# A change to a kernel

A Trainium2 kernel in raw Bass. Each change is traced through the code before it is run; then its result is given, and at the end why.

## The inputs

From the reference program:

~~~python
kernel_name = 'mk_flamingo_gated_d1_seqx_r4_1efb4c'
~~~

The reference program's inputs, by name, type and shape:

~~~text
x: float32 [8, 256, 512]
ctx_512: float32 [8, 256, 128]
g_xattn: float32 [1]
g_ffn: float32 [1]
L0_xattn_q_norm_w: float32 [512]
L0_xattn_k_norm_w: float32 [128]
L0_xattn_w_out: float32 [512, 512]
L0_ffn_A: float32 [64, 16, 512]
L0_ffn_B: float32 [64, 512, 16]
L0_ffn_W: float32 [512, 512]
L0_ffn_bias: float32 [512]
~~~

## The kernel

This version passes the check below. Parts that the changes do not touch are left out, as marked.

~~~python
import numpy as np
import concourse.bass as bass
from concourse import mybir
from contextlib import ExitStack
F32 = mybir.dt.float32
F32R = mybir.dt.float32r
BF16 = mybir.dt.bfloat16
ALU = mybir.AluOpType
ACT = mybir.ActivationFunctionType
AX = mybir.AxisListType
P = 128
BATCHES, SEQ, DIM = 8, 256, 512
TILES = SEQ // P
# ... lines 14 to 17 left out
CHUNKS = DIM // P
ADAPTERS, RANK, TOPK = 64, 16, 4
PER_CHUNK = P // RANK
ROUTES = ADAPTERS // PER_CHUNK
EPS = 1e-5
SCALE = HD ** -0.5
NEG = -1e30
LOWEST = -3.0e38
SHIFT_ROW = 3 * HD
CONST_COLS = {}
_at = 0
for _name, _n in (("ident", P), ("spread_sum", P), ("pick", 2 * HD), ("mask", 2 * P), ("cos", TILES * HD),
                  ("sin", TILES * HD), ("expand", ROUTES * P)):
    CONST_COLS[_name] = (_at, _at + _n)
    _at += _n
N_CONST = _at
# ... lines 34 to 40 stand in the diff
    u += [("A", "st", n) for n in range(4)]
# ... lines 42 to 48 stand in the diff
def bank_of(kind, n):
    return PLACE[(kind, n)] % BANKS
def held_before(kind, n, here, before):
    at = PLACE[(kind, n)]
    for k in range(at - 1, -1, -1):
        if k % BANKS == at % BANKS and UNITS[k][0] in here:
            return (*UNITS[k], 0)
    for k in range(len(UNITS) - 1, -1, -1):
        if k % BANKS == at % BANKS and UNITS[k][0] in before:
            return (*UNITS[k], 1)
    return None
def build(nc, a):
    ctx = ExitStack()
    with ctx:
        def sb(name, shape, dt=F32):
            return ctx.enter_context(nc.sbuf_tensor(name, [P, *shape], dt))
        def sem(name):
            return ctx.enter_context(nc.semaphore(name))
# ... lines 67 to 72 left out
        u_hi = nc.alloc_sbuf_tensor_at("u_hi", [P, ROUTES, SEQ], F32R, offset=arena + half)
        u_lo = nc.alloc_sbuf_tensor_at("u_lo", [P, ROUTES, SEQ], F32R, offset=arena + 2 * half)
        squares = probs1[:, :, :, :].rearrange("p g k c -> p (g k c)")[:, 0:ROUTES * SEQ].rearrange(
            "p (j t) -> p j t", j=ROUTES)
        expand_f = probs1[:, :, :, :].rearrange("p g k c -> p (g k c)")[:, 0:ROUTES * P]
        w_shape = {"o": (CHUNKS, DIM), "a": (CHUNKS, ADAPTERS * RANK), "w": (CHUNKS, DIM), "b": (ROUTES, DIM)}
# ... lines 79 to 82 left out
        x_out = sb("x_out", [TILES, DIM])
# ... lines 84 to 90 left out
        ident, spread_sum, pick, mask = (const[:, slice(*CONST_COLS[k])]
# ... lines 92 to 96 left out
        gates = sb("gates", [2])
# ... lines 98 to 111 left out
        q_stack = sb("q_stack", [HEADS, SEQ], F32R)
        k_stack = sb("k_stack", [KV, SEQ], F32R)
# ... lines 114 to 116 left out
        yT_hi = sb("yT_hi", [CHUNKS, SEQ], F32R)
        yT_lo = sb("yT_lo", [CHUNKS, SEQ], F32R)
        vecs = sb("vecs", [ROUTES, SEQ])
        q_hi, q_lo = vecs[:, 0:CHUNKS, :], vecs[:, CHUNKS:ROUTES, :]
        k_hi, k_lo = roped[:, 0, 0:SEQ], roped[:, 0, SEQ:2 * SEQ]
        spread = sb("spread", [ROUTES, SEQ], BF16)
        ssqT = sb("ssqT", [SEQ])
# ... lines 124 to 128 left out
        chosenT = sb("chosenT", [SEQ], BF16)
        v_hi = sb("v_hi", [SEQ], F32R)
        v_lo = sb("v_lo", [SEQ], F32R)
# ... lines 132 to 134 left out
        stage = [x_out[:, :, :].rearrange("p a b -> p (a b)"),
# ... lines 136 to 138 left out
                 *(probs1[:, g, :, :].rearrange("p k c -> p (k c)") for g in range(1, KV)),
                 x_res[:, :, :].rearrange("p a b -> p (a b)")]
        banks = [ctx.enter_context(nc.psum_tensor(f"bank{k}", [P, 512], F32)) for k in range(BANKS)]
        acc = [ctx.enter_context(nc.psum_tensor(f"acc{t}", [P, 512], F32)) for t in range(TILES)]
        def bank(kind, n):
            return banks[bank_of(kind, n)]
        PER = dict(
            x_loaded=16, ctx_loaded=16, values_loaded=16, res_loaded=16, stacked0=96, stacked1=96, stacked2=96, stacked3=96, shift_stacked=32,
            x_out_free=32,
# ... lines 148 to 156 stand in the diff
                "w_lo_by_pool", "w_lo_by_dve", *(f"w{s}_loaded" for s in range(len(stage))), "tables", "gated", "constants", "expand_ready", "fills", "exponents")
        S = {k: sem(k) for k in (*PER, *ONCE)}
        def wait(eng, name, batch, done=None):
            eng.wait_ge(S[name], PER[name] * batch + (PER[name] if done is None else done))
        def settled_wait(eng, name, batch, done=None):
            value = PER[name] * batch + (PER[name] if done is None else done)
            if not isinstance(batch, int):
                value = eng.compute_val(value)
                eng.wait_ge(S[name], 1)
            eng.wait_ge(S[name], value)
        def split_lo(eng, c):
            s = c % len(stage)
            eng.wait_ge(S["w_hi_done"], c + 1)
            ins = eng.tensor_tensor(w_part(w_lo, c), stage[s], w_part(w_hi, c).bitcast(F32), ALU.subtract)
# ... lines 171 to 174 left out
        def wait_split(eng, c):
            if c == X_OUT_LAST:
                eng.wait_ge(S["x_out_free"], 32)
            elif c in LO_BY_POOL:
                eng.wait_ge(S["w_lo_by_pool"], LO_BY_POOL.index(c) + 1)
            else:
                eng.wait_ge(S["w_lo_by_dve"], LO_BY_DVE.index(c) + 1)
        def wait_all_split(eng):
            eng.wait_ge(S["x_out_free"], 32)
            eng.wait_ge(S["w_lo_by_pool"], len(LO_BY_POOL) - 1)
            eng.wait_ge(S["w_lo_by_dve"], len(LO_BY_DVE))
        READ = {"yT": lambda n: ("yT_lo_ready", n + 1), "scores": lambda n: ("maxed", 2 * n + 2),
                "vecs": lambda n: ("vecs_ready", n + 1), "ssq": lambda n: ("ssqT_ready", 1),
                "maxT": lambda n: ("minus_ready", 1), "normT": lambda n: ("norms_taken", 1),
# ... lines 189 to 195 stand in the diff
            g, t, pair = u // 4, u // 2 % 2, u % 2
            return (GROUP * g + 2 * pair, GROUP * g + 2 * pair + 1), t
        def tile_of(u):
            return (u, 0, 0) if u < KV else ((u - KV) // 2, 1 - (u - KV) % 2, 1)
        def chain(eng, name, batch):
            count = [0]
            def did(ins, last=False):
                count[0] += 1
                assert count[0] <= PER[name]
# ... lines 205 to 210 left out
        def run(eng, step):
            step(-1, "NX", "")
            step(0, "ANX", "N")
# ... lines 214 to 220 left out
        def _(sp):
            def load_x(n):
                sp.dma_start(x_next[:, :, :], a["x"][n].rearrange("(t p) c -> p t c", p=P)
                             ).then_inc(S["x_loaded"], 16)
                sp.dma_start(ctx_next[:, :, :], a["ctx"][n].rearrange("(t p) c -> p t c", p=P)
                             ).then_inc(S["ctx_loaded"], 16)
            def load_values(b):
                sp.dma_start(values[:, :, :], a["ctx"][b].rearrange("(t p) c -> p t c", p=P)
                             ).then_inc(S["values_loaded"], 16)
            def load_res(b):
                sp.dma_start(x_res[:, :, :], a["x"][b].rearrange("(t p) c -> p t c", p=P)
                             ).then_inc(S["res_loaded"], 16)
            def step(i, here, before):
                if here == "NX":
                    load_x(0)
                    sp.dma_start(trig, a["const"][:, CONST_COLS["cos"][0]:CONST_COLS["sin"][1]]
                                 ).then_inc(S["trig_loaded"], 16)
                    sp.dma_start(qw_b, a["qw"].broadcast_to([P, DIM])).then_inc(S["vectors_loaded"], 16)
                    sp.dma_start(kw_b, a["kw"].broadcast_to([P, CTX])).then_inc(S["vectors_loaded"], 16)
                    sp.dma_start(const[:, :], a["const"][:, 0:N_KEPT]).then_inc(S["const_loaded"], 16)
                    sp.dma_start(gates[:, 0:1], a["g_x"].broadcast_to([P, 1])).then_inc(S["gates_loaded"], 16)
                    sp.dma_start(gates[:, 1:2], a["g_f"].broadcast_to([P, 1])).then_inc(S["gates_loaded"], 16)
                    sp.dma_start(gated_bias[:, :], a["bias"].broadcast_to([P, DIM])).then_inc(S["gates_loaded"], 16)
                    sp.dma_start(expand_f, a["const"][:, slice(*CONST_COLS["expand"])]
                                 ).then_inc(S["expand_loaded"], 16)
                if "A" in here:
                    if "A" in before:
                        wait(sp, "pv_done", i - 1)
                    load_values(i)
                    if "F" in here:
                        wait(sp, "biased", i - 1)
                        wait(sp, "y_ready", i - 1)
                    if here != "ANX":
                        load_res(i)
                    wait(sp, "minus_ready", i)
                    for t in range(TILES):
                        sp.dma_start(q_stack[SHIFT_ROW:SHIFT_ROW + 1, :, t * P:(t + 1) * P].bitcast(F32),
                                     minus_max[t * HEADS:(t + 1) * HEADS, :]).then_inc(S["shift_stacked"], 16)
                    if here == "ANX":
                        wait_split(sp, 7)
                        load_res(i)
                if "X" in here:
# ... lines 263 to 269 stand in the diff
                            to = slice(part * HD, (part + 1) * HD)
                            sp.dma_start(q_stack[to, g * GROUP:(g + 1) * GROUP, :].bitcast(F32), qs[rows]
                                         ).then_inc(S[f"stacked{g}"], 16)
                            sp.dma_start(k_stack[to, g, :].bitcast(F32), ks[rows]).then_inc(S[f"stacked{g}"], 16)
                if "F" in here:
                    for t in range(TILES):
                        wait(sp, "out_ready", i - 1, t + 1)
                        sp.dma_start(a["out"][i - 1][t * P:(t + 1) * P, :], x_out[:, t, :]
                                     ).then_inc(S["x_out_free"], 16)
            run(sp, step)
            wait(sp, "x_out_free", BATCHES)
        @block.tensor
        def _(pe):
            def step(i, here, before):
                def take(kind, n, implied=None):
# ... lines 285 to 287 left out
                        name, count = READ[k](m)
                        if name != implied:
                            wait(pe, name, i + AHEAD[stage_] - ago, count)
                    return bank(kind, n)
                def products(out, terms, name, first=True, last=True):
                    for k, (l, r) in enumerate(terms):
                        ins = nc.tensor.matmul(out, l, r, start=(first and k == 0),
                                               stop=(last and k == len(terms) - 1), skip_group_check=True)
                    if name:
# ... lines 297 to 303 stand in the diff
                    ins.then_inc(S["yT_done"], 1)
                def scores(u):
                    heads, t = heads_of(u)
                    if u % GROUP == 0:
                        wait(pe, f"stacked{heads[0] // GROUP}", i)
                    ps = take("scores", u)
                    for k, h in enumerate(heads):
                        ins = nc.tensor.matmul(ps[:, k * SEQ:(k + 1) * SEQ],
                                               q_stack[0:SHIFT_ROW, h, t * P:(t + 1) * P],
                                               k_stack[0:SHIFT_ROW, h // GROUP, :], start=True, stop=True)
                    ins.then_inc(S["scores_done"], 1)
                def adapter_vecs(v):
                    if v == 0:
                        wait(pe, "yT_hi_ready", f)
                    ps = take("vecs", v)
                    for k in range(2):
                        cols = slice((2 * v + k) * P, (2 * v + k + 1) * P)
                        terms = [(w[:, c, cols], y[:, c, :]) for w, y in
                                 ((w_hi["a"], yT_hi), (w_lo["a"], yT_hi), (w_hi["a"], yT_lo)) for c in range(CHUNKS)]
                        out = ps[:, k * SEQ:(k + 1) * SEQ]
                        products(out, terms[:2 * CHUNKS], None, last=False)
                        if v == 0 and k == 0:
                            wait(pe, "yT_lo_ready", f)
                        products(out, terms[2 * CHUNKS:], "vecs_done" if k else None, first=False)
                def squared_norms():
                    wait(pe, "squared", f)
                    ps = take("ssq", 0)
                    for parity in range(2):
                        for q in range(4):
                            ins = nc.tensor.matmul(ps[q * HD:(q + 1) * HD, 0:SEQ],
# ... lines 334 to 338 left out
                    wait(pe, "ssqT_ready", f)
                    ps = take("normT", 0)
                    for t in range(TILES):
                        ins = nc.tensor.transpose(ps[:, t * P:(t + 1) * P], ssqT[:, t * P:(t + 1) * P], ident)
                    ins.then_inc(S["normT_done"], 1)
                def maxima_transposed():
                    wait(pe, "maxed", i)
                    ps = take("maxT", 0)
                    nc.tensor.transpose(ps[0:TILES * HEADS, 0:P], maxima[:, :], ident).then_inc(S["maxT_done"], 1)
                def base(t, start, end):
                    if start == end:
                        return
                    toks = slice(t * P, (t + 1) * P)
                    terms = [(y[:, c, toks], w[:, c, :]) for y, w in
                             ((yT_hi, w_hi["w"]), (yT_lo, w_hi["w"]), (yT_hi, w_lo["w"])) for c in range(CHUNKS)]
                    products(acc[t][:, :], terms[start:end], None, first=(start == 0), last=False)
                def scores_T(u):
                    if u == 0:
                        wait(pe, "shift_stacked", i)
                    ps = take("st", u)
                    g, kb, t = tile_of(u)
                    nc.tensor.matmul(ps[:, :], k_stack[0:SHIFT_ROW + 1, g, kb * P:(kb + 1) * P],
                                     q_stack[0:SHIFT_ROW + 1, g * GROUP:(g + 1) * GROUP, t * P:(t + 1) * P],
                                     start=True, stop=True).then_inc(S["st_done"], 1)
# ... lines 363 to 368 left out
                def mask_spread(v):
# ... lines 370 to 372 left out
                    for k in range(2):
                        ins = nc.tensor.matmul(ps[:, k * SEQ:(k + 1) * SEQ], expand[:, 2 * v + k, :], chosenT[:, :],
                                               start=True, stop=True)
                    ins.then_inc(S["spread_done"], 1)
                def attend(u):
# ... lines 378 to 383 left out
                    ps = take("pv", u)
# ... lines 385 to 391 left out
                def chosen_sum():
                    if not A:
                        ps = take("vsum", 0)
                        for j in range(ROUTES):
                            if j % 2 == 0:
                                wait(pe, "picked", f, j // 2 + 1)
                            ins = nc.tensor.matmul(ps[:, 0:SEQ], spread_sum, vecs[:, j, :], start=(j == 0),
# ... lines 399 to 401 left out
                    wait(pe, "vsum_ready", f)
                    ps = take("vsum", 0)
                    nc.tensor.matmul(ps[:, 0:SEQ], spread_sum, ssqT[:, :], start=True, stop=True
                                     ).then_inc(S["vsum_done"], 1)
                def qk_transposed(u):
# ... lines 407 to 410 left out
                    ps = take("qkT", u)
                    for c in range(CHUNKS if u < TILES else TILES):
                        src = roped[:, u, c * P:(c + 1) * P] if u < TILES else k_rope[:, c, :]
                        ins = nc.tensor.transpose(ps[:, c * P:(c + 1) * P], src, ident)
                    ins.then_inc(S["qkT_done"], 1)
                def project(t):
                    wait(pe, "o_hi_ready", i, t + 1)
                    ps = take("proj", t)
                    terms = [(o[:, t, c * P:(c + 1) * P], w[:, c, :]) for o, w in
                             ((o_hi, w_hi["o"]), (o_hi, w_lo["o"]), (o_lo, w_hi["o"])) for c in range(CHUNKS)]
# ... lines 421 to 445 stand in the diff
                            scores(4 * v + k)
                    if F:
                        adapter_vecs(v)
                if F:
                    base(0, 0, 4)
                if A:
                    maxima_transposed()
                if F:
                    squared_norms()
                    base(0, 4, 12 if A else 6)
                    norms_transposed()
                    base(0, 12 if A else 6, 12)
                    base(1, 0, 3)
                if A:
                    for u in range(4):
                        scores_T(u)
                if F:
                    base(1, 3, 5 if A else 3)
                    mask_transposed()
                if A:
                    for u in range(4, 6):
                        scores_T(u)
                if F:
# ... lines 469 to 475 stand in the diff
                if N and not F:
                    for u in range(3):
                        qk_transposed(u)
                if A:
                    attend(0)
                    attend(1)
                if N and F:
                    for u in range(3):
                        qk_transposed(u)
                if A:
                    attend(2)
# ... lines 487 to 492 stand in the diff
                    project(0)
                    project(1)
                if here == "ANX":
                    wait_all_split(pe)
# ... lines 497 to 503 stand in the diff
            def load_weights(c):
                s = c % len(stage)
                if c >= len(stage):
                    wait_split(act, c - len(stage))
                nc.scalar.dma_start(stage[s], a["weights"][c]).then_inc(S[f"w{s}_loaded"], 16)
            def split_hi(c):
                act.wait_ge(S[f"w{c % len(stage)}_loaded"], 16 * (c // len(stage) + 1))
                nc.scalar.copy(w_part(w_hi, c), stage[c % len(stage)]).then_inc(S["w_hi_done"], 1)
            def step(i, here, before):
                f, n = i - 1, i + 1
                def exponentials(u):
# ... lines 515 to 517 left out
                    nc.scalar.activation(to, bank("st", u)[:, :], ACT.Exp).then_inc(S["exp_done"], 1)
                def quotient_hi(t):
                    wait(act, "quotient_ready", i, t + 1)
                    nc.scalar.copy(o_hi[:, t, :], scratch[:, 1, :]).then_inc(S["o_hi_ready"], 1)
# ... lines 522 to 526 left out
                        split_hi(c)
                if here == "ANX":
                    act.wait_ge(S["expand_loaded"], 16)
                    nc.scalar.copy(expand[:, :, :].rearrange("p j c -> p (j c)"), expand_f
                                   ).then_inc(S["expand_ready"], 1)
                    act.wait_ge(S["gates_loaded"], 48)
                    nc.scalar.activation(gates[:, :], gates[:, :], ACT.Tanh).then_inc(S["gated"], 1)
                    for c in range(3, len(stage)):
                        split_hi(c)
                    wait(act, "stacked3", i)
# ... lines 537 to 547 stand in the diff
                        nc.scalar.activation(squares[:, 2 * v:2 * v + 2, :], ps, ACT.Square).then_inc(S["squared"], 1)
                        if v == 0 and "A" in here:
                            for g in range(KV):
                                wait(act, f"stacked{g}", i)
                        nc.scalar.copy(vecs[:, 2 * v:2 * v + 2, :], ps).then_inc(S["vecs_ready"], 1)
                if "A" in here:
                    wait(act, "maxT_done", i)
                    nc.scalar.mul(minus_max[0:TILES * HEADS, :].bitcast(F32R), bank("maxT", 0)[0:TILES * HEADS, 0:P],
                                  -1.0).then_inc(S["minus_ready"], 1)
# ... lines 557 to 559 left out
                if "F" in here:
                    wait(act, "ssq_done", f)
                    nc.scalar.copy(ssqT[:, :], bank("ssq", 0)[:, 0:SEQ]).then_inc(S["ssqT_ready"], 1)
# ... lines 563 to 565 left out
                if "F" in here:
                    wait(act, "maskT_done", f)
                    nc.scalar.copy(chosenT[:, :], bank("maskT", 0)[:, :].bitcast(BF16)[:, 0:SEQ]
# ... lines 569 to 574 left out
                        exponentials(u)
                if "F" in here:
                    for v in range(4):
                        wait(act, "spread_done", f, v + 1)
                        nc.scalar.copy(spread[:, 2 * v:2 * v + 2, :],
                                       bank("spread", v)[:, :].rearrange("p (k t) -> p k t", k=2)
                                       ).then_inc(S["spread_ready"], 1)
                if "A" in here:
                    for u in range(6, 12):
# ... lines 584 to 599 stand in the diff
                    wait(act, "vsum_done", f)
# ... lines 601 to 606 stand in the diff
            def tables():
                cos, sin = (trig[:, k * TILES * HD:(k + 1) * TILES * HD] for k in range(2))
                todo = []
                for heads, w, to_cos, to_sin in ((HEADS, qw_b, q_cos, q_sin), (KV, kw_b, k_cos, k_sin)):
                    hd = HD // 2
                    for t in range(TILES):
                        at = lambda ap, s: ap.rearrange("p (h s d) -> p h s d", h=heads, s=2)[:, :, s, :]
                        wide = lambda ap, s: ap[:, t * HD + s * hd:t * HD + (s + 1) * hd].unsqueeze(1).broadcast_to(
                            [P, heads, hd])
# ... lines 616 to 618 left out
                for out, l, r in todo:
                    dve.tensor_tensor(out, l, r, ALU.mult).then_inc(S["tables"], 1)
                return len(todo)
            def statistics(n):
# ... lines 623 to 634 left out
                did(dve.tensor_scalar(rms[:, 0, :], aggr[:, :, 1], HD * (1.0 + EPS), HD * EPS * EPS,
                                      ALU.mult, ALU.add))
                did(dve.tensor_tensor(rms[:, 1, :], k_aggr[:, :, 0], k_aggr[:, :, 0], ALU.mult))
                settle()
                dve.scalar_tensor_tensor(out=rms[:, 1, :], in0=k_aggr[:, :, 1], scalar=EPS, in1=rms[:, 1, :],
                                         op0=ALU.add, op1=ALU.add).then_inc(S["rms_ready"], 1)
            normed, product = scratch[:, 0, :], scratch[:, 1, :]
            def rotate_queries(n, t, part, after):
                out = roped[:, t, :].rearrange("p (n g d) -> p g n d", n=GROUP, g=KV)
                heads = lambda ap: ap.rearrange("p (g n d) -> p g n d", g=KV, n=GROUP)
                if part == 0:
                    if t == 0:
                        wait(dve, "rooted", n)
                    dve.tensor_scalar(normed, x_next[:, t, :], aggr[:, t, 0:1], rms[:, 0, t:t + 1],
                                      ALU.subtract, ALU.mult).then_inc(S["q_step"], 1)
                    wait(dve, "q_step", n, 4 * t + 1)
                    for s in range(2):
                        dve.tensor_tensor(halves(product, s), halves(normed, 1 - s), halves(q_sin[:, t, :], s),
                                          ALU.mult).then_inc(S["q_step"], 1)
                else:
# ... lines 655 to 657 left out
                    dve.tensor_tensor(out, heads(normed), heads(q_cos[:, t, :]), ALU.mult).then_inc(S["q_step"], 1)
                    wait(dve, "q_step", n, 4 * t + 4)
                    dve.tensor_tensor(out, out, heads(product), ALU.add).then_inc(S["q_roped"], 1)
            def rotate_keys(n):
                did, settle = chain(dve, "k_step", n)
                for t in range(TILES):
                    did(dve.tensor_scalar(k_norm[:, t, :], ctx_next[:, t, :], rms[:, 1, t:t + 1], None, ALU.mult))
# ... lines 665 to 667 left out
                did(dve.tensor_tensor(flat(k_rope), flat(k_norm), flat(k_cos), ALU.mult))
                wait(dve, "q_roped", n)
                for s in range(2):
                    did(dve.tensor_tensor(swap(product[:, 0:TILES * CTX], s), swap(flat(k_norm), 1 - s),
                                          swap(flat(k_sin), s), ALU.mult))
                settle()
                dve.tensor_tensor(flat(k_rope), flat(k_rope), product[:, 0:TILES * CTX], ALU.add
                                  ).then_inc(S["k_roped"], 1)
            def maxima_of(b, units):
                for u in units:
                    (heads, t), ps = heads_of(u), bank("scores", u)
# ... lines 679 to 681 left out
                    for k, h in enumerate(heads):
                        keys = (t + 1) * P
                        slot = probs0[:, u % 4, k * SEQ:k * SEQ + keys]
                        dve.tensor_tensor_reduce(slot, ps[:, k * SEQ:k * SEQ + keys],
                                                 mask[:, 2 * P - keys:2 * P], 1.0, LOWEST, ALU.add, ALU.max,
                                                 maxima[:, t * HEADS + h:t * HEADS + h + 1]).then_inc(S["maxed"], 1)
            def route(f):
                did, settle = chain(dve, "route_step", f)
                wait(dve, "normT_done", f)
                dve.tensor_copy(norms[:, :, 0:ADAPTERS].rearrange("p t (q a) -> p t q a", q=4),
                                bank("normT", 0)[:, 0:TILES * P].rearrange("p (t q a) -> p t q a", t=TILES, q=4
# ... lines 693 to 706 left out
            def choose(f, add):
                for v in range(4):
                    wait(dve, "spread_ready", f, v + 1)
                    if v == 0:
                        wait(dve, "vecs_ready", f)
                    part = vecs[:, 2 * v:2 * v + 2, :]
                    dve.tensor_tensor(part, part, spread[:, 2 * v:2 * v + 2, :], ALU.mult).then_inc(S["picked"], 1)
                if not add:
                    return
                wait(dve, "picked", f)
                dve.tensor_reduce(ssqT[:, :], vecs[:, :, :].rearrange("p j t -> p t j"), AX.X, ALU.add
                                  ).then_inc(S["vsum_ready"], 1)
# ... lines 719 to 724 stand in the diff
                               ).then_inc(S["norm_step"], 1)
                wait(dve, "norm_step", b, 2 * t + 1)
                dve.transpose(sums, inverse[:, :].unsqueeze(2).broadcast_to([P, DIM // HD, HD])
                              ).then_inc(S["norm_step"], 1)
            def quotient(b, t):
# ... lines 730 to 736 stand in the diff
                wait(dve, "o_hi_ready", b, t + 1)
                dve.tensor_tensor(o_lo[:, t, :], scratch[:, 1, :], o_hi[:, t, :].bitcast(F32), ALU.subtract
                                  ).then_inc(S["o_lo_ready"], 1)
            def v_low(f):
                wait(dve, "v_hi_ready", f)
                dve.tensor_tensor(v_lo[:, :], bank("vsum", 0)[:, 0:SEQ], v_hi[:, :].bitcast(F32), ALU.subtract
                                  ).then_inc(S["v_lo_ready"], 1)
            def spread_v(f, b):
                if b is not None:
                    wait(dve, "pv_done", b)
                for k in range(2):
                    js = slice(4 * k, 4 * k + 4)
                    dve.tensor_tensor(u_hi[:, js, :], spread[:, js, :],
                                      v_hi[:, :].bitcast(F32).unsqueeze(1).broadcast_to([P, 4, SEQ]), ALU.mult
# ... lines 751 to 764 stand in the diff
                    wait(dve, "proj_done", b, t + 1)
                    if t == 0:
                        wait(dve, "res_loaded", b)
                    dve.scalar_tensor_tensor(out=x_res[:, t, :], in0=bank("proj", t)[:, :], scalar=gates[:, 0:1],
                                             in1=x_res[:, t, :], op0=ALU.mult, op1=ALU.add
                                             ).then_inc(S["x1_ready"], 1)
                    wait(dve, "x1_ready", b, t + 1)
                    did(dve.bn_stats(r_stats[:, t, :], x_res[:, t, :]))
                    settled_wait(dve, "y_step", b, 2 * t + 1)
                    did(dve.bn_aggr(r_aggr[:, t, :], r_stats[:, t, :]))
                    settle()
                    dve.tensor_scalar(r_rms[:, t:t + 1], r_aggr[:, t, 1:2], EPS, None, ALU.add
                                      ).then_inc(S["var_ready"], 1)
                    wait(dve, "y_rooted", b, t + 1)
                    dve.tensor_scalar(scratch[:, t, :], x_res[:, t, :], r_aggr[:, t, 0:1], r_rms[:, t:t + 1],
                                      ALU.subtract, ALU.mult).then_inc(S["y_ready"], 1)
            def result(f):
                wait(dve, "biased", f)
                for t in range(TILES):
                    wait(dve, "acc_done", f, t + 1)
                    dve.scalar_tensor_tensor(out=x_out[:, t, :], in0=acc[t][:, :], scalar=gates[:, 1:2],
                                             in1=x_out[:, t, :], op0=ALU.mult, op1=ALU.add
                                             ).then_inc(S["out_ready"], 1)
            def step(i, here, before):
                f, n = i - 1, i + 1
                if here == "NX":
                    dve.memset(ones[:, :], 1.0).then_inc(S["fills"], 1)
                    dve.memset(k_stack[SHIFT_ROW:SHIFT_ROW + 1, :, :].bitcast(F32), 1.0).then_inc(S["fills"], 1)
                    dve.memset(norms[:, :, ADAPTERS:], -1.0).then_inc(S["fills"], 1)
                    dve.memset(wanted[:, :, :], -1.0).then_inc(S["fills"], 1)
                    dve.memset(chosen[:, :, :], 0.0).then_inc(S["fills"], 1)
                    dve.wait_ge(S["fills"], 5)
                    statistics(n)
                    dve.wait_ge(S["trig_loaded"], 16)
                    dve.wait_ge(S["vectors_loaded"], 32)
# ... lines 800 to 813 stand in the diff
                if "A" in here:
                    maxima_of(i, range(0, 4))
                    if "N" in here and "F" in here:
                        rotate_queries(n, 0, 0, "A" in here)
                    maxima_of(i, range(4, 8))
                    if "N" in here and "F" in here:
                        rotate_queries(n, 0, 1, "A" in here)
                    maxima_of(i, range(8, HEADS))
                if here == "ANX":
                    split_lo(dve, 7)
                if "N" in here:
# ... lines 825 to 835 left out
                    route(f)
                    choose(f, "A" in here)
                if "N" in here and "F" not in here:
                    low_queries(n, 0)
                    low_queries(n, 1)
                    low_keys(n)
                if here == "ANX":
                    split_lo(dve, 11)
                if "A" in here:
# ... lines 845 to 860 stand in the diff
                    quotient_lo(i, 1)
                if "F" in here:
                    spread_v(f, i if "A" in here else None)
                if here == "NX":
                    dve.wait_ge(S["gated"], 1)
                    dve.tensor_scalar(gated_bias[:, :], gated_bias[:, :], gates[:, 1:2], None, ALU.mult
                                      ).then_inc(S["gated"], 1)
                if "A" in here:
# ... lines 869 to 874 stand in the diff
        @block.gpsimd
        def _(pool):
            def step(i, here, before):
                f, n = i - 1, i + 1
                def root(batch):
                    wait(pool, "rms_ready", batch)
                    flat = rms[:, :, :].rearrange("p a t -> p (a t)")
                    pool.tensor_tensor(flat, flat, minus_half[:, :], ALU.pow).then_inc(S["rooted"], 1)
                if here == "NX":
                    pool.memset(minus_half[:, :], -0.5).then_inc(S["exponents"], 1)
                    pool.wait_ge(S["exponents"], 1)
# ... lines 886 to 891 left out
                if "F" in here:
# ... lines 893 to 895 left out
                    pool.tensor_tensor(x_out[:, :, :], x_res[:, :, :],
                                       gated_bias[:, :].unsqueeze(1).broadcast_to([P, TILES, DIM]), ALU.add
                                       ).then_inc(S["biased"], 1)
                if "A" in here:
                    for u in range(8):
# ... lines 901 to 903 left out
                        pool.affine_select(out=block_, in_=block_, compare_op=ALU.is_ge, fill=0.0, base=0,
                                           pattern=[[0, GROUP], [1, P]], channel_multiplier=-1
                                           ).then_inc(S["masked"], 1)
                if "F" in here:
                    wait(pool, "v_lo_ready", f)
                    if "A" in here:
                        wait(pool, "pv_done", i)
                    for k in range(2):
                        js = slice(4 * k, 4 * k + 4)
                        pool.tensor_tensor(u_lo[:, js, :], spread[:, js, :],
                                           v_lo[:, :].bitcast(F32).unsqueeze(1).broadcast_to([P, 4, SEQ]), ALU.mult
# ... lines 915 to 930 left out
def constants():
    t = np.zeros((P, N_CONST), np.float32)
    def put(name, value):
        t[:, slice(*CONST_COLS[name])] = np.asarray(value, np.float32).reshape(P, -1)
# ... lines 935 to 943 left out
    freqs = np.outer(np.arange(SEQ, dtype=np.float32), inv.astype(np.float32)).astype(np.float32)
# ... lines 945 to 952 left out
def kernel(**inputs):
    import concourse.bacc as bacc
    from concourse.bass_utils import run_bass_kernel_spmd
    w_out, A, B, W = (np.asarray(inputs[k]) for k in ("L0_xattn_w_out", "L0_ffn_A", "L0_ffn_B", "L0_ffn_W"))
    o = w_out.reshape(DIM, KV, GROUP, HD).transpose(1, 3, 2, 0).reshape(P, CHUNKS * DIM)
    at = A.reshape(ADAPTERS * RANK, CHUNKS, P).transpose(2, 1, 0).reshape(P, -1)
    wt = W.reshape(DIM, CHUNKS, P).transpose(2, 1, 0).reshape(P, -1)
# ... lines 960 to 974 left out
    a["out"] = nc.dram_tensor("out_0", (BATCHES, SEQ, DIM), F32, kind="ExternalOutput").ap()
# ... lines 976 to 978 left out
~~~

## The check

Each version is built for the chip and then run in the instruction-level simulator with its race detector on. The run must end, and the outputs must be finite and agree with the reference within bounds. A version can fail by a data race, a semaphore race, a deadlock, NaN or inf, wrong values, a read of memory that it has not written, or a refusal by the build. The simulator fills memory that was never written with NaN and refuses most reads of bytes that still belong to an earlier tile.

## Change 1, to the kernel above

~~~diff
--- before.py
+++ after.py
@@ -34,7 +34,7 @@
 N_KEPT = CONST_COLS["mask"][1]
 BANKS = 6
 def _unit_order():
-    u = [("F", "yT", 0), ("F", "yT", 1)]
+    u = []
     for v in range(4):
         u += [("A", "scores", 4 * v + k) for k in range(4)] + [("F", "vecs", v)]
     u += [("A", "maxT", 0), ("F", "ssq", 0), ("F", "normT", 0)]
@@ -42,7 +42,8 @@
     u += [("F", "maskT", 0)] + [("A", "st", n) for n in range(4, 6)]
     u += [("F", "spread", v) for v in range(4)] + [("A", "st", n) for n in range(6, 12)]
     u += [("A", "pv", 0), ("A", "pv", 1), ("N", "qkT", 0), ("N", "qkT", 1), ("N", "qkT", 2)]
-    u += [("A", "pv", 2), ("A", "pv", 3), ("F", "vsum", 0), ("A", "proj", 0), ("A", "proj", 1)]
+    u += [("A", "pv", 2), ("A", "pv", 3), ("F", "vsum", 0)]
+    u += [("A", "yT", 0), ("A", "yT", 1), ("A", "proj", 0), ("A", "proj", 1)]
     return u
 UNITS = _unit_order()
 PLACE = {(kind, n): at for at, (_, kind, n) in enumerate(UNITS)}
@@ -148,9 +149,9 @@
             yT_done=2, scores_done=16, vecs_done=4, ssq_done=1, maxT_done=1, normT_done=1, st_done=12,
             maskT_done=1, spread_done=4, pv_done=4, vsum_done=1, qkT_done=3, proj_done=2, acc_done=2,
             yT_hi_ready=2, vecs_ready=4, squared=4, ssqT_ready=1, minus_ready=1, exp_done=12, chosenT_ready=1,
-            spread_ready=4, o_hi_ready=2, v_hi_ready=1, qk_hi_ready=3,
+            spread_ready=4, o_hi_ready=2, v_hi_ready=1, q_hi_ready=2, k_hi_ready=1,
             yT_lo_ready=2, maxed=32, norms_taken=1, routed=1, stat_step=10, q_step=8, k_step=5, q_roped=2, k_roped=1, picked=4,
-            vsum_ready=1, sums_taken=2, norm_step=4, quotient_ready=2, o_lo_ready=2, v_lo_ready=1, u_hi_ready=2, qk_lo_ready=3,
+            vsum_ready=1, sums_taken=2, norm_step=4, quotient_ready=2, o_lo_ready=2, v_lo_ready=1, u_hi_ready=2, q_lo_ready=2, k_lo_ready=1,
             x1_ready=2, y_step=4, rms_ready=1, var_ready=2, y_ready=2, out_ready=2, route_step=5,
             biased=1, masked=8, rooted=1, y_rooted=2, u_lo_ready=2)
         ONCE = ("const_loaded", "trig_loaded", "expand_loaded", "vectors_loaded", "gates_loaded", "w_hi_done",
@@ -189,7 +190,7 @@
                 "st": lambda n: ("exp_done", n + 1), "maskT": lambda n: ("chosenT_ready", 1),
                 "spread": lambda n: ("spread_ready", n + 1),
                 "pv": lambda n: (("sums_taken", "quotient_ready")[n % 2], n // 2 + 1),
-                "vsum": lambda n: ("v_lo_ready", 1), "qkT": lambda n: ("qk_lo_ready", n + 1),
+                "vsum": lambda n: ("v_lo_ready", 1), "qkT": lambda n: ("k_lo_ready", 1) if n == 2 else ("q_lo_ready", n + 1),
                 "proj": lambda n: ("x1_ready", n + 1)}
         AHEAD = {"A": 0, "F": -1, "N": 1}
         def heads_of(u):
@@ -263,7 +264,8 @@
                     wait(sp, "k_roped", i + 1)
                     load_x(i + 2)
                 if "N" in here:
-                    wait(sp, "qk_lo_ready", i + 1)
+                    wait(sp, "k_lo_ready", i + 1)
+                    wait(sp, "q_lo_ready", i + 1)
                     for g in range(KV):
                         rows = slice(g * HD, (g + 1) * HD)
                         for part, (qs, ks) in enumerate(((q_hi, k_hi), (q_lo, k_hi), (q_hi, k_lo))):
@@ -297,7 +299,7 @@
                         ins.then_inc(S[name], 1)
                 f, n = i - 1, i + 1
                 def y_transposed(t):
-                    wait(pe, "y_ready", f, t + 1)
+                    wait(pe, "y_ready", i, t + 1)
                     ps = take("yT", t)
                     for c in range(CHUNKS):
                         ins = nc.tensor.transpose(ps[:, c * P:(c + 1) * P], scratch[:, t, c * P:(c + 1) * P], ident)
@@ -421,25 +423,27 @@
                     products(ps[:, :], terms[:2 * CHUNKS], None, last=False)
                     wait(pe, "o_lo_ready", i, t + 1)
                     products(ps[:, :], terms[2 * CHUNKS:], "proj_done", first=False)
-                def delta(t):
+                def delta(t, between=None):
                     toks = slice(t * P, (t + 1) * P)
                     for k in range(2):
                         if t == 0:
                             wait(pe, "u_hi_ready", f, k + 1)
                         products(acc[t][:, :], [(u_hi[:, j, toks], w[:, j, :]) for w in (w_hi["b"], w_lo["b"])
                                                 for j in range(4 * k, 4 * k + 4)], None, first=False, last=False)
+                        if k == 0 and between:
+                            between()
                     if t == 0:
                         wait(pe, "u_lo_ready", f)
                     products(acc[t][:, :], [(u_lo[:, j, toks], w_hi["b"][:, j, :]) for j in range(ROUTES)],
                              "acc_done", first=False)
+                def both_y_transposed():
+                    y_transposed(0)
+                    y_transposed(1)
                 if here == "NX":
                     pe.wait_ge(S["const_loaded"], 16)
                     pe.wait_ge(S["constants"], 1)
                     pe.wait_ge(S["fills"], 5)
                 F, A, N = "F" in here, "A" in here, "N" in here
-                if F:
-                    y_transposed(0)
-                    y_transposed(1)
                 for v in range(4):
                     if A:
                         for k in range(4):
@@ -469,7 +473,8 @@
                     base(1, 5 if A else 3, 9 if A else 5)
                     for v in range(4):
                         mask_spread(v)
-                    base(1, 9 if A else 5, 12)
+                    if A:
+                        base(1, 9, 12)
                 if A:
                     for u in range(6, 12):
                         scores_T(u)
@@ -487,6 +492,8 @@
                     attend(3)
                 if F:
                     chosen_sum()
+                    if not A:
+                        base(1, 5, 12)
                 if A:
                     if here == "ANX":
                         wait_split(pe, 1)
@@ -497,7 +504,9 @@
                     pe.wait_ge(S["expand_ready"], 1)
                 if F:
                     delta(0)
-                    delta(1)
+                    delta(1, both_y_transposed if A else None)
+                elif A:
+                    both_y_transposed()
             run(pe, step)
         @block.scalar
         def _(act):
@@ -537,11 +546,6 @@
                     for c in range(len(stage), len(W_PIECES)):
                         load_weights(c)
                 if "F" in here:
-                    for t in range(TILES):
-                        wait(act, "yT_done", f, t + 1)
-                        nc.scalar.copy(yT_hi[:, :, t * P:(t + 1) * P],
-                                       bank("yT", t)[:, :].rearrange("p (c q) -> p c q", c=CHUNKS)
-                                       ).then_inc(S["yT_hi_ready"], 1)
                     for v in range(4):
                         ps = bank("vecs", v)[:, :].rearrange("p (k t) -> p k t", k=2)
                         wait(act, "vecs_done", f, v + 1)
@@ -584,16 +588,21 @@
                         exponentials(u)
                 if here == "ANX":
                     split_hi(len(W_PIECES) - 1)
+                def high_keys():
+                    wait(act, "qkT_done", n)
+                    nc.scalar.copy(k_hi.bitcast(F32R), bank("qkT", 2)[:, 0:SEQ]).then_inc(S["k_hi_ready"], 1)
                 if "N" in here:
+                    if "F" in here:
+                        high_keys()
                     for t in range(TILES):
                         wait(act, "qkT_done", n, t + 1)
                         if t == 0 and "F" in here:
                             wait(act, "vsum_ready", f)
                         nc.scalar.copy(q_hi[:, :, t * P:(t + 1) * P].bitcast(F32R),
                                        bank("qkT", t)[:, :].rearrange("p (c q) -> p c q", c=CHUNKS)
-                                       ).then_inc(S["qk_hi_ready"], 1)
-                    wait(act, "qkT_done", n)
-                    nc.scalar.copy(k_hi.bitcast(F32R), bank("qkT", 2)[:, 0:SEQ]).then_inc(S["qk_hi_ready"], 1)
+                                       ).then_inc(S["q_hi_ready"], 1)
+                    if "F" not in here:
+                        high_keys()
                 if "A" in here:
                     quotient_hi(0)
                 if "F" in here:
@@ -601,6 +610,11 @@
                     nc.scalar.copy(v_hi[:, :], bank("vsum", 0)[:, 0:SEQ]).then_inc(S["v_hi_ready"], 1)
                 if "A" in here:
                     quotient_hi(1)
+                    for t in range(TILES):
+                        wait(act, "yT_done", i, t + 1)
+                        nc.scalar.copy(yT_hi[:, :, t * P:(t + 1) * P],
+                                       bank("yT", t)[:, :].rearrange("p (c q) -> p c q", c=CHUNKS)
+                                       ).then_inc(S["yT_hi_ready"], 1)
             run(act, step)
         @block.vector
         def _(dve):
@@ -719,6 +733,8 @@
             sums = scratch[:, 0, :]
             def inverse_sums(b, t):
                 wait(dve, "pv_done", b, 2 * t + 1)
+                if t:
+                    wait(dve, "quotient_ready", b, t)
                 dve.transpose(sums, bank("pv", 2 * t)[:, :]).then_inc(S["sums_taken"], 1)
                 wait(dve, "sums_taken", b, t + 1)
                 dve.reciprocal(inverse[:, :], sums.rearrange("p (k r) -> p k r", r=HD)[:, :, 0]
@@ -730,7 +746,7 @@
                 wait(dve, "norm_step", b, 2 * t + 2)
                 wait(dve, "pv_done", b, 2 * t + 2)
                 if t:
-                    wait(dve, "o_hi_ready", b, t)
+                    wait(dve, "o_lo_ready", b, t)
                 dve.tensor_tensor(scratch[:, 1, :], bank("pv", 2 * t + 1)[:, :], sums, ALU.mult
                                   ).then_inc(S["quotient_ready"], 1)
             def quotient_lo(b, t):
@@ -751,14 +767,14 @@
                                       ).then_inc(S["u_hi_ready"], 1)
             def low_queries(n, t):
                 cols = slice(t * P, (t + 1) * P)
-                wait(dve, "qk_hi_ready", n, t + 1)
+                wait(dve, "q_hi_ready", n, t + 1)
                 dve.tensor_tensor(q_lo[:, :, cols].bitcast(F32R),
                                   bank("qkT", t)[:, :].rearrange("p (c q) -> p c q", c=CHUNKS),
-                                  q_hi[:, :, cols], ALU.subtract).then_inc(S["qk_lo_ready"], 1)
+                                  q_hi[:, :, cols], ALU.subtract).then_inc(S["q_lo_ready"], 1)
             def low_keys(n):
-                wait(dve, "qk_hi_ready", n)
+                wait(dve, "k_hi_ready", n)
                 dve.tensor_tensor(k_lo.bitcast(F32R), bank("qkT", 2)[:, 0:SEQ], k_hi, ALU.subtract
-                                  ).then_inc(S["qk_lo_ready"], 1)
+                                  ).then_inc(S["k_lo_ready"], 1)
             def residual(b):
                 did, settle = chain(dve, "y_step", b)
                 for t in range(TILES):
@@ -800,14 +816,6 @@
                     dve.wait_ge(S["tables"], tables())
                     dve.wait_ge(S["const_loaded"], 16)
                     dve.tensor_copy(ident_bf[:, :], ident).then_inc(S["constants"], 1)
-                if "F" in here:
-                    for t in range(TILES):
-                        wait(dve, "yT_hi_ready", f, t + 1)
-                        cols = slice(t * P, (t + 1) * P)
-                        dve.tensor_tensor(yT_lo[:, :, cols],
-                                          bank("yT", t)[:, :].rearrange("p (c q) -> p c q", c=CHUNKS),
-                                          yT_hi[:, :, cols].bitcast(F32), ALU.subtract
-                                          ).then_inc(S["yT_lo_ready"], 1)
                 if here == "ANX":
                     split_lo(dve, 5)
                     split_lo(dve, 6)
@@ -845,16 +853,14 @@
                     inverse_sums(i, 0)
                     quotient(i, 0)
                 if "N" in here and "F" in here:
-                    low_queries(n, 0)
-                if "A" in here:
+                    low_keys(n)
+                if "A" in here:
+                    inverse_sums(i, 1)
                     quotient_lo(i, 0)
-                    inverse_sums(i, 1)
-                if "N" in here and "F" in here:
-                    low_queries(n, 1)
-                if "A" in here:
                     quotient(i, 1)
                 if "N" in here and "F" in here:
-                    low_keys(n)
+                    low_queries(n, 0)
+                    low_queries(n, 1)
                 if "F" in here:
                     v_low(f)
                 if "A" in here:
@@ -869,6 +875,14 @@
                     residual(i)
                 if "X" in here and here != "ANX":
                     statistics(n + 1)
+                if "A" in here:
+                    for t in range(TILES):
+                        wait(dve, "yT_hi_ready", i, t + 1)
+                        cols = slice(t * P, (t + 1) * P)
+                        dve.tensor_tensor(yT_lo[:, :, cols],
+                                          bank("yT", t)[:, :].rearrange("p (c q) -> p c q", c=CHUNKS),
+                                          yT_hi[:, :, cols].bitcast(F32), ALU.subtract
+                                          ).then_inc(S["yT_lo_ready"], 1)
                 if "F" in here:
                     result(f)
             run(dve, step)
~~~

### Trace

1. The diff, hunk by hunk.
 - `_unit_order`: yT0 and yT1 move from F at the front to A, ahead of proj. The bank numbers from scores0 to vsum shift.
 - `PER`: `qk_hi_ready` and `qk_lo_ready` split into q (2) and k (1) semaphores.
 - `READ["qkT"]` and the SP wait before stacking follow the split.
 - `y_transposed` waits `y_ready` of `i`.
 - `delta` gets a callback. The transposes leave the head of PE's F step, and base(1) is re-cut when A is absent.
 - ACT: the yT_hi copies go to the end of the A part. `high_keys` goes before the queries when F is present.
 - DVE: `sums` and `scratch[:, 1]` get new waits. The low parts are reordered. The yT_lo block moves from the start of the F step to after `residual` and `statistics`, before `result(f)`.

2. Banks. There are 52 units. scores0-3 are at 0-3, vecs0-3 at 4, 9, 14, 19, maxT 20, ssq 21, normT 22. st0-3 are at 23-26, maskT 27, st4-5 28-29, spread 30-33, st6-11 34-39. pv0-1 are at 40-41, qkT0-2 42-44, pv2-3 45-46, vsum 47, yT0-1 48-49, proj0-1 50-51. PE issues proj before yT although yT comes first in the list. Can that mislead `held_before`? yT uses banks 0 and 1, proj banks 2 and 3, so neither is the other's holder. yT0 follows qkT0 (`q_lo_ready` 1) or st8, and yT1 follows qkT1 or st9. The next step's scores0 (bank 0) finds yT0 and waits `yT_lo_ready`. Closed.

3. Does the callback in `delta(1)` deadlock? PE waits `y_ready` for `i`. DVE reaches it through `residual(i)`, which needs `proj_done` (issued earlier on PE), `res_loaded` and `y_rooted`. Before that DVE runs `v_low` and `spread_v`, which need `v_hi_ready` from `chosen_sum`, also earlier on PE. PE's `u_lo_ready` wait in `delta(0)` needs Pool after `v_lo_ready` and `pv_done`. ACT waits `yT_done` only after `quotient_hi(1)`. The Pool lines for `y_rooted` are left out; the printed ones show no cycle.

4. Middle trip on DVE and ACT. `high_keys` waits `qkT_done` 3, so PE has finished reading `roped[:, 0]` before k_hi overwrites it. `low_keys` waits `k_hi_ready`. `inverse_sums(1)` rewrites `scratch[:, 0]` after `quotient_ready` 1, so quotient(0)'s read is over. `quotient(1)` rewrites `scratch[:, 1]` after `o_lo_ready` 1, which itself follows `o_hi_ready` 1, so both readers are done. ACT's q_hi copies need `vsum_ready`, which `choose` posts earlier on DVE. No cycle appears. SP waits for k 1 and q 2, all the writers. The increments match PER.

5. Are yT_hi and yT_lo overwritten while PE still reads batch f? base and adapter_vecs come before `both_y_transposed` on PE. The Trainium skill states that matmuls start and complete in program order, so `yT_done` covers those reads, and ACT and DVE write only after it. The scratch reads by the transposes finish before `yT_hi_ready` 2, which DVE waits for before it goes on to the next step's rotations. Closed.

6. What else did the old place of the yT_lo block order? `base(0, 0, 4)` writes `acc[0]` with `start=True` and has no wait of its own. `result(f)` reads `acc[t]` on DVE at the end of each F step. Formerly yT_lo for batch f was made at the head of step f+1, after `result(f-1)` in DVE's queue. PE waited `yT_lo_ready` in `adapter_vecs(0)` before `base`, and so followed those reads. Now yT_lo of batch i is made before `result(i-1)`, so that semaphore no longer covers the reads.

7. Does another wait cover them in a step with A? Take i=2. `take("vecs", 1)` is at 9, bank 3. Its holder is scores3, so PE waits `maxed` at 32*2+8=72. DVE makes those increments in `maxima_of(2)`, after `result(0)` in its in-order queue. `base(0, 0, 4)` comes after all four vecs, so acc is safe here. The same holds for every step up to i=7.

8. The last step, i=8, here without A, f=7. DVE ended step 7 with yT_lo for batch 7, then `result(6)`. PE's waits before `base(0, 0, 4)` are:
 - `yT_hi_ready` and `yT_lo_ready` for batch 7, at 2*7+2=16. The sixteenth yT_lo increment comes before `result(6)`.
 - take vecs0, bank 4: no earlier unit shares the bank, so the previous step's pv3 counts and PE waits `quotient_ready`.
 - take vecs1, bank 3: proj1, so `x1_ready`.
 - take vecs2, bank 2: proj0, so `x1_ready`.
 - take vecs3, bank 1: yT1, so `yT_lo_ready`.
 All are posted by DVE before `result(6)`. No `maxed` wait exists here, and nothing on PE waits `out_ready`.

9. Could the acc chain itself order the pair? `acc_done` goes from PE to DVE, which lets `result(6)` start but tells PE nothing about its end. ACT's vecs work is not awaited before `base(0)`, and ACT shows no wait on `out_ready` there. The left-out lines inside `take` belong to the holder lookup quoted above. So the `acc[0]` write for batch 7 and DVE's read for batch 6 are unordered. `acc[1]` is alike: before `base(1, 0, 3)` PE waits `squared`, `ssqT_ready` and holders. normT at 22, bank 4, has vecs0 as holder, hence `vecs_ready`, from ACT. None comes from DVE after `result(6)`.

10. How would it show? Adapter products of 96 matmuls separate the end of `delta(1)` from `base(0)`, so DVE probably finishes first and the values may well be right. The order rests on time alone, and both engines touch the same PSUM bank; the Trainium skill says such an overlap raises a collision, with no arbitration. A race detector that follows semaphores reports the pair.

11. Weighing. Bank holders, scratch reuse, the split counters and the callback all close. The acc write-after-read in the final step lost its only ordering edge when the yT_lo block moved ahead of `result`. No deadlock or unwritten read is met earlier. The forecast is a data race on `acc[0]`.

Verdict before the run: it fails with a data race (chance of passing: 8 in 100).

### Result

The version failed with a data race.

~~~text
PsumBankConflict: PSUM bank conflict (core 0): PE WRITE(acc0) and the earlier DVE READ(acc0) both use PSUM bank 6, partitions 0-31, and nothing orders them: the earlier instruction is DVE instruction #1075 and engine PE is only synchronized with DVE instructions through #1074.
Prior Instruction I-3285 : DVE TensorScalarPtr wait:S[acc_done]>=13 out=[dt.float32@x_out_set:[[1024, 128], [1, 512]]] in=[dt.float32@acc0_set:[[512, 128], [1, 512]], dt.float32@gates_set+1:[[2, 128], [1, 1]], dt.float32@x_out_set:[[1024, 128], [1, 512]]] op0=AluOpType.mult reverse0=False op1=AluOpType.add reverse1=False apply_transpose=False is_tensor_scalar_addr=False is_scalar_tensor_tensor=True is_tensor_tensor_scan=False negate_second_output=False  update:S[out_ready]++1
Current Instruction I-1817 :  PE Matmult out=[dt.float32@acc0_set:[[512, 128], [1, 512]]] in=[dt.float32r@w_w_hi_set:[[2048, 128], [1, 512]], dt.float32r@yT_hi_set:[[1024, 128], [1, 128]]] start_tensor_calc=True stop_tensor_calc=False tile_size=(128, 128) tile_position=(0, 0) 
~~~

## Trying a fix

Steps 8 and 9 found this fault. `acc_done>=13` on the DVE line is 2*6+1, so it is `result(6)`; the PE write is `base(0, 0, 4)` for batch 7. PE must wait for `out_ready` of batch `f - 1` where no `maxed` wait exists.

~~~diff
--- before.py
+++ after.py
@@ -452,4 +452,6 @@
                         adapter_vecs(v)
                 if F:
+                    if not A:
+                        wait(pe, "out_ready", f - 1)
                     base(0, 0, 4)
                 if A:
~~~

The new wait asks for 14, posted after both reads of `result(6)`, so it orders acc0 and acc1. Those reads need only the finished batch 6 products and `biased`, so no cycle shows, and `result(7)` counts only after later PE work. Steps with A keep their `maxed` edge. The remaining risk is a second fault later in the last step, though its bank holders and reused buffers appear ordered. Chance of passing: 89 in 100.

The patched version passed the check.

The run confirms that the wait orders acc0 and causes no deadlock; on a chip it was not run. The patch cures the fault. "PE must wait" is too strong: moving `result` ahead of the yT_lo block would also order acc0. Value 14 also holds `base(0, 0, 4)` for the acc1 read, which that product does not need; 13 there and 14 before `base(1, 0, 3)` would be narrower. The acc1 part is not proven alone.

## Why change 1 failed

In the passing kernel, yT_lo of batch 7 was made at the head of the last step, behind `result(6)` in DVE's queue, so the `yT_lo_ready` wait in `adapter_vecs(0)` covered both acc reads. The change makes it in step 7, ahead of `result(6)`, and the last step has no `maxed` wait to stand in.

The rule that the pair must be ordered comes from the message. On a chip only elapsed time separates the pair, with most of the 96 adapter matmuls between, so an actual overlap is possible but not shown (not run).

The trace in hindsight. Steps 6 to 8 decided it. Step 8 named the `yT_lo_ready` value of 16 that comes before batch 6's read, and the missing `maxed` wait. Its sentence "All are posted by DVE before `result(6)`" is false for `yT_hi_ready`, which ACT posts; DVE waits for that count before it makes yT_lo, so it too comes before `result(6)` and the conclusion stands.

The recount holds: 52 units, holders of vecs0 to vecs3 in banks 4, 3, 2 and 1, `maxed` at 72, and 96 matmuls.

Step 10's "probably finishes first" was a guess about timing. Steps 3 and 9 touched left-out lines; the result settles that none of them orders acc0. The acc1 claim in step 9 is not in the message. The patched version's one wait covers both reads, so its pass does not test that claim by itself.

To carry over. When a producer block moves earlier in an in-order queue, list the older reads and writes that its semaphore used to cover for another engine. Then check separately each pipeline step that lacks a stage, here the last, where waits that belong to absent stages vanish.
